# Second-batch tail of the cross-attention kernel: order of the gate, softmax-total and finishing steps on VectorE and GpSimd

A Trainium2 kernel in raw Bass, reviewed for correctness before it was run.

## The reference

~~~python
import numpy as np
import jax
import jax.numpy as jnp
def _softmax(x, axis=-1):
    return jax.nn.softmax(x, axis=axis)
def _gelu(x):
    return jax.nn.gelu(x, approximate=True)
def _silu(x):
    return jax.nn.silu(x)
def _sigmoid(x):
    return jax.nn.sigmoid(x)
def _layernorm(x, axis=-1, eps=1e-05):
    m = jnp.mean(x, axis=axis, keepdims=True)
    v = jnp.var(x, axis=axis, keepdims=True)
    return (x - m) / jnp.sqrt(v + eps)
def _scatter_add(tgt, idx, src, axis=0):
    return tgt.at[idx].add(src)
def _segment_sum(src, seg, n):
    return jax.ops.segment_sum(src, seg, n)
kernel_name = 'mk_xattn_seq_d1_seqx_r4_473709'
def setup_inputs(seed: int=0):
    np.random.seed(seed)
    _w = jnp.asarray
    def _rec_inputs():
        import jax
        import jax.numpy as jnp
        _rk = jax.random.key(seed)
        x = -0.000125 + 0.9999 * jax.random.normal(jax.random.fold_in(_rk, 1), (2, 512, 512), jnp.float32)
        _lenS = 512 - jax.random.randint(jax.random.fold_in(_rk, 7), (2,), 0, max(1, 512 // 4) + 1, jnp.int32)
        _lenS2 = 1024 - jax.random.randint(jax.random.fold_in(_rk, 8), (2,), 0, max(1, 1024 // 4) + 1, jnp.int32)
        _ctx_1024P = jax.random.normal(jax.random.fold_in(_rk, 11), (2, 16, 256), jnp.float32)
        _ctx_1024c = jax.random.dirichlet(jax.random.fold_in(_rk, 511), 0.3 * jnp.ones((16,), jnp.float32), (2, 1024))
        _ctx_1024t = jnp.einsum('bsk,bkd->bsd', _ctx_1024c, _ctx_1024P)
        _ctx_1024t = _ctx_1024t * jax.lax.rsqrt(jnp.mean(jnp.square(_ctx_1024t)) + 1e-12) * 0.953939
        ctx_1024 = 4.13588e-05 + 0.999923 * (_ctx_1024t + 0.3 * jax.random.normal(jax.random.fold_in(_rk, 611), (2, 1024, 256), jnp.float32))
        return (x, ctx_1024)
    x, ctx_1024 = _rec_inputs()
    def _L0_xattn_setup():
        import jax, jax.numpy as jnp
        import numpy as np
        EPS = 1e-06
        def _rmsnorm(x, w):
            var = jnp.mean(jnp.square(x), axis=-1, keepdims=True)
            return x * jax.lax.rsqrt(var + EPS) * w
        key = jax.random.key(seed)
        ks = jax.random.split(key, 6)
        B, N, M = (4, 1024, 512)
        d_model, memory_dim = (512, 256)
        hidden_states = jax.random.normal(ks[0], (B, N, d_model), dtype=jnp.float32)
        memory = jax.random.normal(ks[1], (B, M, memory_dim), dtype=jnp.float32)
        W_mem = jax.random.normal(ks[2], (d_model, memory_dim), dtype=jnp.float32) / np.sqrt(memory_dim)
        W_gate = jax.random.normal(ks[3], (d_model, 2 * d_model), dtype=jnp.float32) / np.sqrt(2 * d_model)
        b_gate = jax.random.normal(ks[4], (d_model,), dtype=jnp.float32) * 0.01
        norm_w = jnp.ones((d_model,), dtype=jnp.float32)
        return {'hidden_states': hidden_states, 'memory': memory, 'W_mem': W_mem, 'W_gate': W_gate, 'b_gate': b_gate, 'norm_w': norm_w}
    _L0_xattn_all = _L0_xattn_setup()
    _L0_xattn_in = {k: v for k, v in _L0_xattn_all.items() if k in ('W_mem', 'W_gate', 'b_gate', 'norm_w')}
    del _L0_xattn_all
    return {'x': x, 'ctx_1024': ctx_1024, 'L0_xattn_W_mem': _L0_xattn_in['W_mem'], 'L0_xattn_W_gate': _L0_xattn_in['W_gate'], 'L0_xattn_b_gate': _L0_xattn_in['b_gate'], 'L0_xattn_norm_w': _L0_xattn_in['norm_w']}
def reference(x, ctx_1024, L0_xattn_W_mem, L0_xattn_W_gate, L0_xattn_b_gate, L0_xattn_norm_w):
    import jax
    import jax.numpy as jnp
    def _L0_xattn_ref(hidden_states, memory, W_mem, W_gate, b_gate, norm_w):
        import jax, jax.numpy as jnp
        import numpy as np
        EPS = 1e-06
        def _rmsnorm(x, w):
            var = jnp.mean(jnp.square(x), axis=-1, keepdims=True)
            return x * jax.lax.rsqrt(var + EPS) * w
        D = hidden_states.shape[-1]
        memory_proj = jnp.einsum('bme,de->bmd', memory, W_mem)
        scores = jnp.einsum('bnd,bmd->bnm', hidden_states, memory_proj) / jnp.sqrt(jnp.float32(D))
        attn = jax.nn.softmax(scores, axis=-1)
        memory_context = jnp.einsum('bnm,bmd->bnd', attn, memory_proj)
        gate_input = jnp.concatenate([hidden_states, memory_context], axis=-1)
        gate = jax.nn.sigmoid(jnp.einsum('bnf,df->bnd', gate_input, W_gate) + b_gate)
        fused = hidden_states + gate * memory_context
        return _rmsnorm(fused, norm_w)
    x = _L0_xattn_ref(x, ctx_1024, L0_xattn_W_mem, L0_xattn_W_gate, L0_xattn_b_gate, L0_xattn_norm_w)
    return x
_drawn_inputs = setup_inputs
def setup_inputs(seed=0):
    import zlib
    import numpy as np
    out = dict(_drawn_inputs(seed))
    spreads = {'L0_xattn_norm_w': (1.0, 0.2)}
    factors = {'L0_xattn_b_gate': 53.777}
    for name, (base, spread) in spreads.items():
        noise = np.random.default_rng([zlib.crc32(name.encode()), seed]).standard_normal(out[name].shape)
        drawn = base * np.exp(spread * noise) if base else spread * noise
        out[name] = jnp.asarray(drawn.astype(out[name].dtype))
    for name, factor in factors.items():
        out[name] = (out[name] * factor).astype(out[name].dtype)
    return out
~~~

## The kernel before

This version passed the check below.

~~~python
import concourse.bass as bass
from concourse import mybir
from contextlib import ExitStack
def xattn_kernel(nc, xT, ctxT, ctxN, w_mem, w_memT, w_gateT, x_rows, b_gate, norm_w, out):
    f32 = mybir.dt.float32
    f32r = mybir.dt.float32r
    ALU = mybir.AluOpType
    ACT = mybir.ActivationFunctionType
    MAX_OF = bass.bass_isa.ReduceOp.max
    SUM_OF = bass.bass_isa.ReduceOp.add
    Q = 32
    P = 128
    B, _, KD, N = xT.shape
    KE, M = ctxT.shape[2:]
    KM = M // P
    D, E = KD * P, KE * P
    T = N // P
    BANK = 512
    SCALE = float(D) ** -0.5
    EPS = 1e-6
    RING = 7
    WARM = 35
    BANKS = 6
    assert N == BANK and D == BANK and M == 2 * BANK and KE == 2 and T == 4
    ctx = ExitStack()
    with ctx:
        def sb(name, shape, dt=f32):
            return ctx.enter_context(nc.sbuf_tensor(name, shape, dt))
        def pair(name, shape):
            return sb(name + "_hi", shape, f32r), sb(name + "_lo", shape, f32r)
        def sem(name):
            return ctx.enter_context(nc.semaphore(name))
        xT_s = pair("xT", [P, B, KD, N])
        ctxT_s = pair("ctxT", [P, KE, M])
        ctxN_s = pair("ctxN", [P, KM, E])
        wm_s = pair("wm", [P, KE, KD, P])
        wmT_s = pair("wmT", [P, KE, D])
        wgT_s = pair("wgT", [P, 2 * KD, D])
        qT_s = pair("qT", [P, KE, N])
        aT_s = [w[:, KD:KD + KE] for w in wgT_s]
        pT_s = pair("pT", [P, KM, N])
        wcT_s = [w[:].rearrange("p c k n -> p c (k n)") for w in wm_s]
        ring = sb("ring", [P, RING, BANK])
        scores_sb = sb("scores_sb", [P, KM, N])
        top = sb("top", [P, N])
        shift = sb("shift", [P, N])
        warm = sb("warm", [P, P], mybir.dt.bfloat16)
        one = sb("one", [P, 1])
        table = sb("table", [P, 1])
        bias = sb("bias", [P, D])
        gain = sb("gain", [P, D])
        xr = sb("xr", [P, 2, D])
        gx = sb("gx", [P, 2, D])
        gate = sb("gate", [P, 2, D])
        res = sb("res", [P, 2, D])
        inv_sum = sb("inv_sum", [P, B * T])
        half_inv = sb("half_inv", [P, B * T])
        mean_sq = sb("mean_sq", [P, B * T + 1])
        rstd = sb("rstd", [P, B * T])
        neg_half = sb("neg_half", [P, 1])
        wide = ctx.enter_context(nc.psum_tensor("wide", [P, BANKS, BANK], f32))
        acc = ctx.enter_context(nc.psum_tensor("acc", [P, 2, BANK], f32))
        blocks = []
        index_of = {}
        def block(key, src, operand, *place):
            hi, lo = (o[(slice(None), *place)] for o in operand)
            index_of[key] = len(blocks)
            blocks.append((src, hi, lo, key))
        def wm_block(c, half):
            ks = slice(half * KD // 2, (half + 1) * KD // 2)
            block(("wm", c, half), w_mem[:, c, ks], wm_s, c, ks)
        def xT_block(b, k):
            block(("xT", b, k), xT[b, :, k], xT_s, b, k)
        def ctxT_block(b, c, h):
            cols = slice(h * BANK, (h + 1) * BANK)
            block(("ctxT", b, c, h), ctxT[b, :, c, cols], ctxT_s, c, cols)
        def ctxN_block(b, j):
            rows = slice(2 * j, 2 * j + 2)
            block(("ctxN", b, j), ctxN[b, :, rows], ctxN_s, rows)
        def wgT_block(k):
            block(("wgT", k), w_gateT[:, k], wgT_s, k)
        wm_block(0, 0)
        xT_block(0, 0)
        xT_block(0, 1)
        wm_block(1, 0)
        wm_block(0, 1)
        xT_block(0, 2)
        xT_block(0, 3)
        wm_block(1, 1)
        for h in range(2):
            for c in range(KE):
                ctxT_block(0, c, h)
        for k in range(KD):
            xT_block(1, k)
        for k in range(KD, 2 * KD):
            wgT_block(k)
        for j in range(KM // 2):
            ctxN_block(0, j)
        for h in range(2):
            for c in range(KE):
                ctxT_block(1, c, h)
        for k in range(KD):
            wgT_block(k)
        for c in range(KE):
            block(("wmT", c), w_memT[:, c], wmT_s, c)
        for j in range(KM // 2):
            ctxN_block(1, j)
        NB = len(blocks)
        LAST = B * T - 1
        HALVES = (slice(0, D // 2), slice(D // 2, D))
        def slot(i):
            hi = blocks[i][1]
            if len(hi.shape) == 2:
                return ring[:, i % RING, 0:hi.shape[1]]
            a, c = hi.shape[1:]
            return ring[:, i % RING, 0:a * c].rearrange("p (a c) -> p a c", a=a)
        ON_DVE = set(range(0, 12)) | {13, 15, 17} | set(range(20, 28))
        HI_ON_DVE = {20, 21}
        dve_hi = [i for i in range(NB) if i in HI_ON_DVE]
        act_hi = [i for i in range(NB) if i not in HI_ON_DVE]
        dve_lo = [i for i in range(NB) if i in ON_DVE]
        pool_lo = [i for i in range(NB) if i not in ON_DVE]
        loaded = [sem(f"loaded{i}") for i in range(NB)]
        vec_loaded = sem("vec_loaded")
        x_loaded = [sem(f"x_loaded{i}") for i in range(2)]
        stored = [sem(f"stored{i}") for i in range(2)]
        warm_set = sem("warm_set")
        one_set = sem("one_set")
        neg_half_set = sem("neg_half_set")
        act_ready = sem("act_ready")
        hi_act = sem("hi_act")
        hi_dve = sem("hi_dve")
        lo_dve = sem("lo_dve")
        lo_pool = sem("lo_pool")
        q_sum = sem("q_sum")
        scores_sum = sem("scores_sum")
        wc_sum = sem("wc_sum")
        a_sum = sem("a_sum")
        gx_sum = sem("gx_sum")
        ga_sum = sem("ga_sum")
        mc_sum = sem("mc_sum")
        q_hi, q_lo = sem("q_hi"), sem("q_lo")
        copied = sem("copied")
        maxed = sem("maxed")
        shift_set = sem("shift_set")
        shifted = sem("shifted")
        exped = sem("exped")
        pT_hi = sem("pT_hi")
        pT_lo = sem("pT_lo")
        summed = sem("summed")
        total_set = sem("total_set")
        total_turned = sem("total_turned")
        wc_hi, wc_lo = sem("wc_hi"), sem("wc_lo")
        a_hi, a_lo = sem("a_hi"), sem("a_lo")
        inv_done = sem("inv_done")
        half_done = sem("half_done")
        gx_done = sem("gx_done")
        arg_done = sem("arg_done")
        tanh_done = sem("tanh_done")
        gated = sem("gated")
        fused = sem("fused")
        ga_half, mc_half = sem("ga_half"), sem("mc_half")
        gated_half, fused_half = sem("gated_half"), sem("fused_half")
        gained, last_gained = sem("gained"), sem("last_gained")
        mean_done = sem("mean_done")
        rstd_done = sem("rstd_done")
        res_done = sem("res_done")
        last_res = sem("last_res")
        def nth_tile(b, t):
            return T * b + t + 1
        def nth_score(b, k):
            return KM * b + k + 1
        def nth_join(b, k):
            return (KM - 1) * b + k
        def nth_chunk(b, c):
            return KE * b + c + 1
        def gx_before(j):
            return {T: (T, T + 1), T + 1: ()}.get(j, (j,))
        uses = [("scores", 0, k) for k in range(KM)] + [("wc", c) for c in range(KE)]
        uses += [("scores", 1, k) for k in range(KM)]
        for j in range(LAST):
            uses += [("gx", n) for n in gx_before(j)] + [("ga", j), ("mc", j)]
        uses += [("gx", LAST)] + [(use, LAST, h) for use in ("ga", "mc") for h in range(2)]
        def bank(*use):
            return uses.index(use) % BANKS
        def wait_bank(eng, *use):
            n = uses.index(use) - BANKS
            if n < 0:
                return
            kind, i = uses[n][0:2]
            if kind == "scores":
                eng.wait_ge(copied, nth_score(i, uses[n][2]))
            else:
                eng.wait_ge({"wc": wc_lo, "gx": gx_done, "ga": arg_done, "mc": gated}[kind],
                            i + 1)
        def wait_hi(eng, i):
            if i in HI_ON_DVE:
                eng.wait_ge(hi_dve, dve_hi.index(i) + 1)
            else:
                eng.wait_ge(hi_act, act_hi.index(i) + 1)
        def wait_lo(eng, i):
            if i in ON_DVE:
                eng.wait_ge(lo_dve, dve_lo.index(i) + 1)
            else:
                eng.wait_ge(lo_pool, pool_lo.index(i) + 1)
        def wait_place(eng, key):
            if key[0:2] == ("ctxT", 1):
                eng.wait_ge(scores_sum, nth_score(0, KM - 1))
            if key[0:2] == ("ctxN", 1):
                eng.wait_ge(a_sum, nth_chunk(0, KE - 1))
        block_ctx = ctx.enter_context(nc.Block())
        @block_ctx.sync
        def _(sp):
            def load_x(j):
                sp.dma_start(xr[:, j % 2], x_rows[j]).then_inc(x_loaded[j % 2], 16)
            for i, (src, _, _, key) in enumerate(blocks):
                if i >= RING:
                    wait_hi(sp, i - RING)
                    wait_lo(sp, i - RING)
                sp.dma_start(slot(i), src).then_inc(loaded[i], 16)
                if key == ("xT", 1, KD - 1):
                    sp.dma_start(bias[:], b_gate.partition_broadcast(P)).then_inc(vec_loaded, 16)
                    sp.dma_start(gain[:], norm_w.partition_broadcast(P)).then_inc(vec_loaded, 16)
                if key == ("wgT", 0):
                    load_x(0)
                    load_x(1)
            for j in range(LAST):
                sp.wait_ge(res_done, j + 1)
                sp.dma_start(out[j], res[:, j % 2]).then_inc(stored[j % 2], 16)
                if j + 2 < B * T:
                    load_x(j + 2)
            sp.wait_ge(last_res, 1)
            sp.dma_start(out[LAST], res[:, LAST % 2]).then_inc(stored[LAST % 2], 16)
            for done in stored:
                sp.wait_ge(done, 16 * B * T // 2)
        @block_ctx.gpsimd
        def _(pool):
            nc.gpsimd.memset(neg_half[:], -0.5).then_inc(neg_half_set, 1)
            def split_lo(i):
                _, hi, lo, key = blocks[i]
                wait_hi(pool, i)
                wait_place(pool, key)
                nc.gpsimd.tensor_tensor(lo, slot(i), hi.bitcast(f32), ALU.subtract).then_inc(lo_pool, 1)
            def maximum(b):
                pool.wait_ge(maxed, nth_join(b, KM - 1))
                if b:
                    pool.wait_ge(total_turned, b)
                nc.gpsimd.partition_all_reduce(shift[:], top[:], P, MAX_OF).then_inc(shift_set, 1)
                pool.wait_ge(shift_set, b + 1)
            def add_probs(b, k):
                pool.wait_ge(exped, nth_score(b, k))
                if k >= 2:
                    pool.wait_ge(summed, nth_join(b, k - 1))
                nc.gpsimd.tensor_tensor(top[:], scores_sb[:, 0] if k == 1 else top[:], scores_sb[:, k],
                                        ALU.add).then_inc(summed, 1)
            def total(b):
                pool.wait_ge(summed, nth_join(b, KM - 1))
                pool.wait_ge(shifted, nth_score(b, KM - 1))
                nc.gpsimd.partition_all_reduce(shift[:], top[:], P, SUM_OF).then_inc(total_set, 1)
            def gain_rows(j):
                pool.wait_ge(fused, j + 1)
                if j == 0:
                    pool.wait_ge(vec_loaded, 32)
                if j >= 2:
                    pool.wait_ge(stored[j % 2], 16 * (j // 2))
                nc.gpsimd.tensor_tensor(res[:, j % 2], gate[:, j % 2], gain[:], ALU.mult)\
                    .then_inc(gained, 1)
            def norm_factor(j):
                pool.wait_ge(mean_done, j + 1 + (j == LAST))
                col = slice(j, j + 1)
                nc.gpsimd.tensor_tensor(rstd[:, col], mean_sq[:, j + (j == LAST):j + (j == LAST) + 1],
                                        neg_half[:], ALU.pow).then_inc(rstd_done, 1)
            for i in (12, 14, 16, 18, 19):
                split_lo(i)
            maximum(0)
            for k in range(1, KM):
                add_probs(0, k)
            total(0)
            for i in range(28, NB):
                split_lo(i)
            maximum(1)
            pool.wait_ge(neg_half_set, 1)
            add_probs(1, 1)
            for j in range(T):
                gain_rows(j)
                norm_factor(j)
                for k in range(2 * j + 2, min(2 * j + 4, KM)):
                    add_probs(1, k)
            total(1)
            for j in range(T, LAST):
                gain_rows(j)
                norm_factor(j)
            norm_factor(LAST)
        @block_ctx.scalar
        def _(act):
            act.wait_ge(one_set, 1)
            nc.scalar.activation(table[:], one[:], ACT.Exp).then_inc(act_ready, 1)
            def split_hi(*ids):
                for i in ids:
                    _, hi, _, key = blocks[i]
                    act.wait_ge(loaded[i], 16)
                    wait_place(act, key)
                    nc.scalar.activation(hi, slot(i), ACT.Copy).then_inc(hi_act, 1)
            def query_hi(b, c):
                act.wait_ge(q_sum, nth_chunk(b, c))
                if b:
                    act.wait_ge(scores_sum, nth_score(b - 1, KM - 1))
                nc.scalar.activation(qT_s[0][:, c], acc[:, c], ACT.Copy, scale=SCALE).then_inc(q_hi, 1)
            def copy_scores(b, k):
                act.wait_ge(scores_sum, nth_score(b, k))
                if b:
                    act.wait_ge(pT_lo, nth_score(b - 1, k))
                    act.wait_ge(summed, nth_join(b - 1, max(k, 1)))
                nc.scalar.activation(scores_sb[:, k], wide[:, bank("scores", b, k)], ACT.Copy)\
                    .then_inc(copied, 1)
            def probabilities(b, k):
                act.wait_ge(shifted, nth_score(b, k))
                nc.scalar.activation(scores_sb[:, k], scores_sb[:, k], ACT.Exp).then_inc(exped, 1)
                act.wait_ge(exped, nth_score(b, k))
                if b and k == 0:
                    act.wait_ge(a_sum, nth_chunk(b - 1, KE - 1))
                nc.scalar.activation(pT_s[0][:, k], scores_sb[:, k], ACT.Copy).then_inc(pT_hi, 1)
            def weight_hi(c):
                act.wait_ge(wc_sum, c + 1)
                nc.scalar.activation(wcT_s[0][:, c], wide[:, bank("wc", c)], ACT.Copy).then_inc(wc_hi, 1)
            def attended_hi(b, c):
                act.wait_ge(a_sum, nth_chunk(b, c))
                if b:
                    act.wait_ge(mc_sum, nth_tile(b - 1, T - 1))
                nc.scalar.activation(aT_s[0][:, c], acc[:, c], ACT.Copy).then_inc(a_hi, 1)
            def gate_tanh(j):
                act.wait_ge(arg_done, j + 1)
                nc.scalar.activation(gate[:, j % 2], gate[:, j % 2], ACT.Tanh, scale=0.5)\
                    .then_inc(tanh_done, 1)
            def normalize(j):
                act.wait_ge(gained, j + 1)
                act.wait_ge(rstd_done, j + 1)
                nc.scalar.activation(res[:, j % 2], res[:, j % 2], ACT.Copy,
                                     scale=rstd[:, j:j + 1]).then_inc(res_done, 1)
            split_hi(0, 1, 2, 3, 4, 5, 6, 7, 8, 9)
            query_hi(0, 0)
            split_hi(10)
            query_hi(0, 1)
            split_hi(11, 12, 13)
            for k in range(KM):
                copy_scores(0, k)
                if k < 6:
                    split_hi(14 + k)
            split_hi(22, 23)
            query_hi(1, 0)
            split_hi(24, 25, 26)
            query_hi(1, 1)
            split_hi(27, 28)
            probabilities(0, 0)
            probabilities(0, 1)
            split_hi(29)
            probabilities(0, 2)
            weight_hi(0)
            probabilities(0, 3)
            probabilities(0, 4)
            weight_hi(1)
            probabilities(0, 5)
            split_hi(30)
            probabilities(0, 6)
            split_hi(31)
            probabilities(0, 7)
            split_hi(32, 33)
            attended_hi(0, 0)
            attended_hi(0, 1)
            for k in range(KM):
                copy_scores(1, k)
                if k < 4:
                    split_hi(34 + k)
            gate_tanh(0)
            probabilities(1, 0)
            probabilities(1, 1)
            for j in range(1, T - 1):
                probabilities(1, 2 * j)
                gate_tanh(j)
                normalize(j - 1)
                probabilities(1, 2 * j + 1)
            probabilities(1, KM - 2)
            probabilities(1, KM - 1)
            gate_tanh(T - 1)
            normalize(T - 2)
            attended_hi(1, 0)
            attended_hi(1, 1)
            normalize(T - 1)
            for j in range(T, LAST):
                gate_tanh(j)
                if j < LAST - 1:
                    normalize(j)
            for h, cols in enumerate(HALVES):
                act.wait_ge(arg_done, LAST + h + 1)
                nc.scalar.activation(gate[:, LAST % 2, cols], gate[:, LAST % 2, cols], ACT.Tanh, scale=0.5)\
                    .then_inc(tanh_done, 1)
            normalize(LAST - 1)
        @block_ctx.vector
        def _(dve):
            nc.vector.memset(warm[:].bitcast(mybir.dt.uint32), 0).then_inc(warm_set, 1)
            nc.vector.memset(one[:], 1.0).then_inc(one_set, 1)
            def split(*ids):
                for i in ids:
                    _, hi, _, key = blocks[i]
                    dve.wait_ge(loaded[i], 16)
                    wait_place(dve, key)
                    nc.vector.tensor_copy(hi, slot(i)).then_inc(hi_dve, 1)
                split_lo(*ids)
            def split_lo(*ids):
                for i in ids:
                    _, hi, lo, key = blocks[i]
                    wait_hi(dve, i)
                    wait_place(dve, key)
                    nc.vector.tensor_tensor(lo, slot(i), hi.bitcast(f32), ALU.subtract).then_inc(lo_dve, 1)
            def query_lo(b, c):
                dve.wait_ge(q_hi, nth_chunk(b, c))
                nc.vector.scalar_tensor_tensor(out=qT_s[1][:, c], in0=acc[:, c], scalar=SCALE,
                                               in1=qT_s[0][:, c].bitcast(f32), op0=ALU.mult,
                                               op1=ALU.subtract).then_inc(q_lo, 1)
            def running_max(b, k):
                dve.wait_ge(copied, nth_score(b, k))
                if k == 1:
                    if b:
                        dve.wait_ge(inv_done, b * P // Q)
                else:
                    dve.wait_ge(maxed, nth_join(b, k - 1))
                nc.vector.tensor_tensor(top[:], scores_sb[:, k],
                                        scores_sb[:, 0] if k == 1 else top[:], ALU.max).then_inc(maxed, 1)
            def shift_scores(b, k):
                dve.wait_ge(shift_set, b + 1)
                dve.wait_ge(copied, nth_score(b, k))
                nc.vector.tensor_tensor(scores_sb[:, k], scores_sb[:, k], shift[:], ALU.subtract)\
                    .then_inc(shifted, 1)
            def probs_lo(b, k):
                dve.wait_ge(pT_hi, nth_score(b, k))
                nc.vector.tensor_tensor(pT_s[1][:, k], scores_sb[:, k], pT_s[0][:, k].bitcast(f32),
                                        ALU.subtract).then_inc(pT_lo, 1)
            def weight_lo(c):
                dve.wait_ge(wc_hi, c + 1)
                nc.vector.tensor_tensor(wcT_s[1][:, c], wide[:, bank("wc", c)], wcT_s[0][:, c].bitcast(f32),
                                        ALU.subtract).then_inc(wc_lo, 1)
            def attended_lo(b, c):
                dve.wait_ge(a_hi, nth_chunk(b, c))
                nc.vector.tensor_tensor(aT_s[1][:, c], acc[:, c], aT_s[0][:, c].bitcast(f32),
                                        ALU.subtract).then_inc(a_lo, 1)
            def inverses(b):
                cols = slice(T * b, T * b + T)
                dve.wait_ge(total_set, b + 1)
                nc.vector.transpose(top[:], shift[:]).then_inc(total_turned, 1)
                dve.wait_ge(total_turned, b + 1)
                by_tile = top[:].rearrange("p (t n) -> p t n", t=T)
                for q in range(P // Q):
                    rows = slice(q * Q, (q + 1) * Q)
                    nc.vector.reciprocal(inv_sum[rows, cols], by_tile[rows, :, q * Q]).then_inc(inv_done, 1)
                dve.wait_ge(inv_done, (b + 1) * P // Q)
                nc.vector.tensor_scalar(half_inv[:, cols], inv_sum[:, cols], 0.5, None, ALU.mult)\
                    .then_inc(half_done, 1)
            def gate_x(b, t):
                j = T * b + t
                if j == 0:
                    dve.wait_ge(vec_loaded, 32)
                dve.wait_ge(gx_sum, j + 1)
                nc.vector.tensor_tensor(gx[:, j % 2], wide[:, bank("gx", j)], bias[:], ALU.add)\
                    .then_inc(gx_done, 1)
            def gate_arg(b, t):
                j = T * b + t
                dve.wait_ge(gx_done, j + 1)
                dve.wait_ge(ga_sum, j + 1)
                if j >= 2:
                    dve.wait_ge(gained, j - 1)
                    dve.wait_ge(mean_done, j - 1)
                nc.vector.scalar_tensor_tensor(out=gate[:, j % 2], in0=wide[:, bank("ga", j)],
                                               scalar=inv_sum[:, j:j + 1], in1=gx[:, j % 2],
                                               op0=ALU.mult, op1=ALU.add).then_inc(arg_done, 1)
            def gated_context(b, t):
                j = T * b + t
                dve.wait_ge(tanh_done, j + 1)
                dve.wait_ge(mc_sum, j + 1)
                nc.vector.scalar_tensor_tensor(out=gate[:, j % 2], in0=gate[:, j % 2], scalar=1.0,
                                               in1=wide[:, bank("mc", j)], op0=ALU.add,
                                               op1=ALU.mult).then_inc(gated, 1)
            def fuse(b, t):
                j = T * b + t
                dve.wait_ge(gated, j + 1)
                dve.wait_ge(half_done, b + 1)
                dve.wait_ge(x_loaded[j % 2], 16 * (j // 2 + 1))
                nc.vector.scalar_tensor_tensor(out=gate[:, j % 2], in0=gate[:, j % 2],
                                               scalar=half_inv[:, j:j + 1], in1=xr[:, j % 2],
                                               op0=ALU.mult, op1=ALU.add).then_inc(fused, 1)
            def mean_square(j):
                dve.wait_ge(fused, j + 1)
                nc.vector.tensor_tensor_reduce(gx[:, j % 2], gate[:, j % 2], gate[:, j % 2], 1.0 / D, EPS,
                                               ALU.mult, ALU.add, mean_sq[:, j:j + 1]).then_inc(mean_done, 1)
            def finish(b, t):
                gated_context(b, t)
                fuse(b, t)
                mean_square(T * b + t)
            def finish_last():
                n = LAST % 2
                dve.wait_ge(gx_done, LAST + 1)
                dve.wait_ge(gained, LAST - 1)
                for h, cols in enumerate(HALVES):
                    dve.wait_ge(ga_half, h + 1)
                    nc.vector.scalar_tensor_tensor(out=gate[:, n, cols],
                                                   in0=wide[:, bank("ga", LAST, h), cols],
                                                   scalar=inv_sum[:, LAST:], in1=gx[:, n, cols],
                                                   op0=ALU.mult, op1=ALU.add).then_inc(arg_done, 1)
                dve.wait_ge(x_loaded[n], 16 * (LAST // 2 + 1))
                def gated_half_row(h, cols):
                    dve.wait_ge(tanh_done, LAST + h + 1)
                    dve.wait_ge(mc_half, h + 1)
                    nc.vector.scalar_tensor_tensor(out=gate[:, n, cols], in0=gate[:, n, cols],
                                                   scalar=1.0, in1=wide[:, bank("mc", LAST, h), cols],
                                                   op0=ALU.add, op1=ALU.mult).then_inc(gated_half, 1)
                def fused_half_row(h, cols):
                    dve.wait_ge(gated_half, h + 1)
                    nc.vector.scalar_tensor_tensor(out=gate[:, n, cols], in0=gate[:, n, cols],
                                                   scalar=half_inv[:, LAST:], in1=xr[:, n, cols],
                                                   op0=ALU.mult, op1=ALU.add).then_inc(fused_half, 1)
                def mean_half(h, cols, start):
                    dve.wait_ge(fused_half, h + 1)
                    if h:
                        dve.wait_ge(mean_done, LAST + 1)
                    nc.vector.tensor_tensor_reduce(gx[:, n, cols], gate[:, n, cols], gate[:, n, cols],
                                                   1.0 / D, start, ALU.mult, ALU.add,
                                                   mean_sq[:, LAST + h:LAST + h + 1]).then_inc(mean_done, 1)
                gated_half_row(0, HALVES[0])
                fused_half_row(0, HALVES[0])
                gated_half_row(1, HALVES[1])
                mean_half(0, HALVES[0], EPS)
                fused_half_row(1, HALVES[1])
                mean_half(1, HALVES[1], mean_sq[:, LAST:LAST + 1])
                dve.wait_ge(stored[n], 16 * (LAST // 2))
                nc.vector.tensor_tensor(res[:, n], gate[:, n], gain[:], ALU.mult).then_inc(last_gained, 1)
                dve.wait_ge(last_gained, 1)
                dve.wait_ge(rstd_done, LAST + 1)
                nc.vector.tensor_scalar(res[:, n], res[:, n], rstd[:, LAST:], None, ALU.mult)\
                    .then_inc(last_res, 1)
            split_lo(0, 1, 2, 3, 4, 5, 6, 7, 8, 9)
            query_lo(0, 0)
            split_lo(10)
            query_lo(0, 1)
            split_lo(11, 13)
            running_max(0, 1)
            running_max(0, 2)
            split_lo(15)
            running_max(0, 3)
            split_lo(17)
            running_max(0, 4)
            split(20)
            running_max(0, 5)
            split(21)
            running_max(0, 6)
            running_max(0, 7)
            split_lo(22, 23)
            query_lo(1, 0)
            split_lo(24, 25)
            query_lo(1, 1)
            shift_scores(0, 0)
            shift_scores(0, 1)
            shift_scores(0, 2)
            split_lo(26)
            probs_lo(0, 0)
            shift_scores(0, 3)
            probs_lo(0, 1)
            shift_scores(0, 4)
            weight_lo(0)
            probs_lo(0, 2)
            shift_scores(0, 5)
            probs_lo(0, 3)
            shift_scores(0, 6)
            probs_lo(0, 4)
            weight_lo(1)
            shift_scores(0, 7)
            probs_lo(0, 5)
            probs_lo(0, 6)
            probs_lo(0, 7)
            split_lo(27)
            attended_lo(0, 0)
            attended_lo(0, 1)
            inverses(0)
            for k in range(1, KM):
                running_max(1, k)
            gate_x(0, 0)
            gate_arg(0, 0)
            shift_scores(1, 0)
            shift_scores(1, 1)
            finish(0, 0)
            for t in range(1, T - 1):
                probs_lo(1, 2 * t - 2)
                gate_x(0, t)
                shift_scores(1, 2 * t)
                gate_arg(0, t)
                probs_lo(1, 2 * t - 1)
                shift_scores(1, 2 * t + 1)
                finish(0, t)
            probs_lo(1, KM - 4)
            shift_scores(1, KM - 2)
            gate_x(0, T - 1)
            shift_scores(1, KM - 1)
            gate_arg(0, T - 1)
            probs_lo(1, KM - 3)
            probs_lo(1, KM - 2)
            probs_lo(1, KM - 1)
            finish(0, T - 1)
            attended_lo(1, 0)
            attended_lo(1, 1)
            for t in range(T - 1):
                gate_x(1, t)
                if t == 0:
                    inverses(1)
                gate_arg(1, t)
                finish(1, t)
            gate_x(1, T - 1)
            finish_last()
        @block_ctx.tensor
        def _(pe):
            HI, LO = 0, 1
            PASSES = ((HI, HI), (HI, LO), (LO, HI))
            def keep_warm(n):
                for _ in range(n):
                    nc.tensor.matmul(wide[:, BANKS - 1, 0:P], warm[:], warm[:], start=True, stop=True)
            def product(psum, terms, done):
                n = 0
                for left, right in PASSES:
                    for stationary, moving, wait in terms:
                        if (left, right) == (HI, HI) and wait is not None:
                            wait(HI)
                        if (left, right) == (HI, LO) and wait is not None:
                            wait(LO)
                        last = nc.tensor.matmul(psum, stationary(left), moving(right), start=(n == 0),
                                                stop=(n == 3 * len(terms) - 1))
                        n += 1
                last.then_inc(done, 1)
            def input_wait(key):
                def wait(half):
                    if half == HI:
                        wait_hi(pe, index_of[key])
                    else:
                        wait_lo(pe, index_of[key])
                return wait
            def queries(b, c, ks):
                if b and ks[0] == 0:
                    pe.wait_ge(q_lo, nth_chunk(b - 1, c))
                for k in ks:
                    wm_i, xT_i = index_of["wm", c, 2 * k // KD], index_of["xT", b, k]
                    for left, right in ((HI, HI), (LO, HI), (HI, LO)):
                        if (left, right) == (HI, HI):
                            wait_hi(pe, wm_i)
                            wait_hi(pe, xT_i)
                        elif left == LO:
                            wait_lo(pe, wm_i)
                        else:
                            wait_lo(pe, xT_i)
                        last = nc.tensor.matmul(acc[:, c], wm_s[left][:, c, k], xT_s[right][:, b, k],
                                                start=(k == 0 and (left, right) == (HI, HI)),
                                                stop=(k == KD - 1 and (left, right) == (HI, LO)))
                if ks[-1] == KD - 1:
                    last.then_inc(q_sum, 1)
            def scores(b, *ks):
                for c in range(KE):
                    for k in ks:
                        if c == 0:
                            wait_bank(pe, "scores", b, k)
                        i = index_of["ctxT", b, c, k * P // BANK]
                        first = k * P % BANK == 0
                        for left, right in ((HI, HI), (LO, HI), (HI, LO)):
                            if (left, right) == (HI, HI) and first:
                                wait_hi(pe, i)
                                pe.wait_ge(q_hi, nth_chunk(b, c))
                            if left == LO and first:
                                wait_lo(pe, i)
                            if right == LO and first:
                                pe.wait_ge(q_lo, nth_chunk(b, c))
                            last = nc.tensor.matmul(wide[:, bank("scores", b, k)],
                                                    ctxT_s[left][:, c, k * P:(k + 1) * P],
                                                    qT_s[right][:, c],
                                                    start=(c == 0 and (left, right) == (HI, HI)),
                                                    stop=(c == KE - 1 and right == LO))
                        if c == KE - 1:
                            last.then_inc(scores_sum, 1)
            def gate_weights(c):
                wait_bank(pe, "wc", c)
                product(wide[:, bank("wc", c)],
                        [(lambda s, k=k: wm_s[s][:, c, k], lambda s, k=k: wgT_s[s][:, KD + k],
                          input_wait(("wgT", KD + k))) for k in range(KD)], wc_sum)
            def attended(b):
                if b == 0:
                    pe.wait_ge(q_lo, nth_chunk(1, KE - 1))
                else:
                    pe.wait_ge(a_lo, nth_chunk(b - 1, KE - 1))
                for k in range(KM):
                    ctx_i = index_of["ctxN", b, k // 2]
                    for left, right in ((HI, HI), (LO, HI), (HI, LO)):
                        if (left, right) == (HI, HI):
                            wait_hi(pe, ctx_i)
                            pe.wait_ge(pT_hi, nth_score(b, k))
                        elif left == LO:
                            wait_lo(pe, ctx_i)
                        else:
                            pe.wait_ge(pT_lo, nth_score(b, k))
                        for c in range(KE):
                            last = nc.tensor.matmul(acc[:, c], ctxN_s[left][:, k, c * P:(c + 1) * P],
                                                    pT_s[right][:, k],
                                                    start=(k == 0 and (left, right) == (HI, HI)),
                                                    stop=(k == KM - 1 and right == LO))
                            if k == KM - 1 and right == LO:
                                last.then_inc(a_sum, 1)
            def gate_from_x(b, t):
                j = T * b + t
                wait_bank(pe, "gx", j)
                rows = slice(t * P, (t + 1) * P)
                product(wide[:, bank("gx", j)],
                        [(lambda s, k=k: xT_s[s][:, b, k, rows], lambda s, k=k: wgT_s[s][:, k],
                          input_wait(("wgT", k)) if j == 0 else None) for k in range(KD)], gx_sum)
            def from_attended(b, t):
                j = T * b + t
                rows = slice(t * P, (t + 1) * P)
                if t == 0:
                    pe.wait_ge(a_lo, nth_chunk(b, KE - 1))
                if j == 0:
                    pe.wait_ge(wc_lo, KE)
                whole = slice(0, D)
                for use, weights, done, done_half in (("ga", wcT_s, ga_sum, ga_half),
                                                      ("mc", wmT_s, mc_sum, mc_half)):
                    for h, cols in enumerate(HALVES if j == LAST else (whole,)):
                        key = (use, j, h) if j == LAST else (use, j)
                        wait_bank(pe, *key)
                        product(wide[:, bank(*key), cols],
                                [(lambda s, c=c: aT_s[s][:, c, rows], lambda s, c=c: weights[s][:, c, cols],
                                  input_wait(("wmT", c)) if j == 0 and use == "mc" else None)
                                 for c in range(KE)], done_half if j == LAST else done)
            pe.wait_ge(warm_set, 1)
            keep_warm(WARM)
            halves = (range(0, KD // 2), range(KD // 2, KD))
            for ks in halves:
                for c in range(KE):
                    queries(0, c, ks)
            scores(0, 0, 1, 2)
            for k in range(3, KM):
                scores(0, k)
            queries(1, 0, range(KD))
            queries(1, 1, range(KD))
            gate_weights(0)
            gate_weights(1)
            attended(0)
            for k in range(KM):
                scores(1, k)
            for j in range(B * T):
                if j == T:
                    attended(1)
                for n in gx_before(j):
                    gate_from_x(n // T, n % T)
                from_attended(j // T, j % T)
def kernel(x, ctx_1024, L0_xattn_W_mem, L0_xattn_W_gate, L0_xattn_b_gate, L0_xattn_norm_w):
    import numpy as np
    import concourse.bacc as bacc
    from concourse.bass_utils import run_bass_kernel_spmd
    P = 128
    x, mem, wm, wg = (np.asarray(a) for a in (x, ctx_1024, L0_xattn_W_mem, L0_xattn_W_gate))
    B, N, D = x.shape
    M, E = mem.shape[1:]
    KD, KE, KM = D // P, E // P, M // P
    arrays = {
        "xT": x.reshape(B, N, KD, P).transpose(0, 3, 2, 1),
        "ctxT": mem.reshape(B, M, KE, P).transpose(0, 3, 2, 1),
        "ctxN": mem.reshape(B, KM, P, E).transpose(0, 2, 1, 3),
        "w_mem": wm.reshape(KD, P, KE, P).transpose(1, 2, 0, 3),
        "w_memT": wm.reshape(D, KE, P).transpose(2, 1, 0),
        "w_gateT": wg.reshape(D, 2 * KD, P).transpose(2, 1, 0),
        "x_rows": x.reshape(B * N // P, P, D),
        "b_gate": np.asarray(L0_xattn_b_gate),
        "norm_w": np.asarray(L0_xattn_norm_w),
    }
    arrays = {name: np.ascontiguousarray(a) for name, a in arrays.items()}
    nc = bacc.Bacc("TRN2", target_bir_lowering=False, num_devices=1)
    args = [nc.dram_tensor(name, a.shape, mybir.dt.from_np(a.dtype), kind="ExternalInput").ap()
            for name, a in arrays.items()]
    out = nc.dram_tensor("out", (B * N // P, P, D), mybir.dt.float32, kind="ExternalOutput").ap()
    xattn_kernel(nc, *args, out)
    r = run_bass_kernel_spmd(nc, [arrays], core_ids=[0])
    return r.results[0]["out"].reshape(B, N, D)
~~~

## The change

The change shortens the second batch's tail by moving work ahead of the steps that wait on ScalarE. GpSimd computes the second softmax total before it serves row tile 3. VectorE takes the inverses at once and then adds the bias for tile t+1 before it finishes tile t, so that the `gx` PSUM bank is released sooner and the tanh wait is filled. Because `gate_x` now runs a tile ahead, the `mean_done` wait that protects the two-slot `gx` buffer moves from `gate_arg` into `gate_x`.

~~~diff
--- before.py
+++ after.py
@@ -280,15 +280,15 @@
                 split_lo(i)
             maximum(1)
             pool.wait_ge(neg_half_set, 1)
             add_probs(1, 1)
-            for j in range(T):
+            for j in range(T - 1):
                 gain_rows(j)
                 norm_factor(j)
-                for k in range(2 * j + 2, min(2 * j + 4, KM)):
+                for k in (2 * j + 2, 2 * j + 3):
                     add_probs(1, k)
             total(1)
-            for j in range(T, LAST):
+            for j in range(T - 1, LAST):
                 gain_rows(j)
                 norm_factor(j)
             norm_factor(LAST)
         @block_ctx.scalar
@@ -458,8 +458,10 @@
             def gate_x(b, t):
                 j = T * b + t
                 if j == 0:
                     dve.wait_ge(vec_loaded, 32)
+                if j >= 2:
+                    dve.wait_ge(mean_done, j - 1)
                 dve.wait_ge(gx_sum, j + 1)
                 nc.vector.tensor_tensor(gx[:, j % 2], wide[:, bank("gx", j)], bias[:], ALU.add)\
                     .then_inc(gx_done, 1)
             def gate_arg(b, t):
@@ -467,9 +469,8 @@
                 dve.wait_ge(gx_done, j + 1)
                 dve.wait_ge(ga_sum, j + 1)
                 if j >= 2:
                     dve.wait_ge(gained, j - 1)
-                    dve.wait_ge(mean_done, j - 1)
                 nc.vector.scalar_tensor_tensor(out=gate[:, j % 2], in0=wide[:, bank("ga", j)],
                                                scalar=inv_sum[:, j:j + 1], in1=gx[:, j % 2],
                                                op0=ALU.mult, op1=ALU.add).then_inc(arg_done, 1)
             def gated_context(b, t):
@@ -604,15 +605,14 @@
             probs_lo(1, KM - 1)
             finish(0, T - 1)
             attended_lo(1, 0)
             attended_lo(1, 1)
+            inverses(1)
+            gate_x(1, 0)
             for t in range(T - 1):
-                gate_x(1, t)
-                if t == 0:
-                    inverses(1)
                 gate_arg(1, t)
+                gate_x(1, t + 1)
                 finish(1, t)
-            gate_x(1, T - 1)
             finish_last()
         @block_ctx.tensor
         def _(pe):
             HI, LO = 0, 1
~~~

## The check

The check is the build for the chip, then a run in the instruction-level simulator with its race detector on. The run must end, and the outputs must be finite and agree with the reference within bounds. The ways it can end:

A. it passes
B. a data race: two accesses to the same memory (SBUF, PSUM or DRAM) that nothing orders, a PSUM bank conflict among them
C. a semaphore race: a wait that different increments can meet, or an increment or clear that is not ordered with a wait and can change what the wait sees
D. deadlock or hang: instructions wait on each other for ever, whether the build finds the cycle, the simulator stops, or the run times out
E. NaN or inf turns up in an output or on the way
F. wrong values: finite, but they differ from the reference by more than the check allows
G. a read of memory that was never written or still holds another tile's data, or an access out of bounds
H. the build refuses the kernel: no space, an operand or instruction that the hardware rules do not allow, or a check of the builder such as low-precision accumulation
I. the chip stops the program with an error

## The review, before the run

**Deadlock from running `gate_x` ahead.** This is the main risk. VectorE now runs inverses(1), x4, arg4, x5, finish4, arg5, x6, finish5, arg6, x7, finish6, `finish_last`. TensorE runs gx4, gx5, ga4, mc4, ga5, mc5, gx6, ga6, mc6, gx7, then the halves of tile 7.

In `uses`, gx4 is entry 30, gx5 31, ga4 32, mc4 33, ga5 34, mc5 35, gx6 36, ga6 37, mc6 38, gx7 39, and the halves are 40 to 43. With six banks:
- x5 needs gx5, which TensorE issues before ga4. gx5 waits for ga2.
- x6 needs gx6. Before it, ga5 waits for `arg_done` 4 and mc5 for `gated` 4. gx6 itself waits for `gx_done` 5 (x4). All come before x6.
- x7 needs gx7. ga6 waits for `gx_done` 6 (x5), mc6 for `arg_done` 5, and gx7 for `gated` 5 (finish4). All come before x7.
- The halves wait for `arg_done` 6, `gated` 6, `gx_done` 7 and `arg_done` 7. All are met before `finish_last`.

No step waits on a finish that VectorE has postponed behind it.

**`gx` slots.** `gate_x(j)` overwrites `gx[:, j % 2]`, last read by `gate_arg(j-2)` and last written by `mean_square(j-2)`. The new `dve.wait_ge(mean_done, j - 1)` requires that `mean_square(j-2)` has completed, and that follows its `gate_arg` through `arg_done`, tanh and `gated`. x5 waits for 4, x6 for 5 and x7 for 6, each already issued. `finish(j)` in between writes only the other slot.

**`gate` slots.** `gate_arg(j)` must follow the reads in `mean_square(j-2)` and `gain_rows(j-2)`. `gained >= j - 1` stays. The `mean_done` wait is now in `gate_x(j)`, always earlier on the same queue. For tile 7, x7's wait for 6 covers `mean_square(5)`, and `finish_last` waits for `gained` 6.

**GpSimd order.** Before, j = 3 had an empty `add_probs` range. Now j = 0, 1, 2 give k = 2..7, so with k = 1 `summed` still reaches 14 before `total(1)`. `total(1)` overwrites `shift` after `shifted` 16 and reads `top` after `summed` 14.

It no longer waits for tile 3 to be fused. It needs no such wait, since neither buffer is touched there. `gain_rows` and `norm_factor` still run j = 0..6 in order, then `norm_factor(LAST)`, so `gained` and `rstd_done` keep their meaning.

**`inverses(1)` first.** It waits for `total_set` 2. That needs `add_probs(1, 7)`, hence finish(0, 2), and exponentials that ScalarE issues before `gate_tanh(3)`. None depends on gx4. It writes `top` only after the reduction that read it. `inv_done` 8 is waited for before `gate_arg(1, 0)` reads `inv_sum`, and `half_done` 2 guards `fuse`.

**ScalarE and stores.** `normalize(3)` needs `gained` 4. `gain_rows(3)` itself waits only for `fused` 4 and `stored[1]` 16. Tiles 4, 5 and 6 need stores of tiles 2, 3 and 4, and the last row needs tile 5's store. Each depends on an earlier `normalize`. `gate_tanh(5)` follows `normalize(4)`, which needs finish4, and VectorE issues finish4 before it waits for tanh 6.

**PSUM.** Bank assignment and waits are unchanged. Moving `gate_x` ahead of the previous tile's finish releases its `gx` bank sooner. The six `wide` banks and two `acc` banks still fill PSUM's eight.

**Semaphore meaning.** `gx_done`, `arg_done`, `mean_done` and `gated` are each incremented by VectorE alone, in tile order. No wait can be met by the wrong increment.

**Build, memory and numerics.** No new operand, shape, dtype or buffer. Values and arithmetic order are unchanged.

**Least trust:** `gate_x(1, t + 1)` before `finish(1, t)`, above all x7. gx7 reuses mc4's bank while finish6 is still pending; it holds because `gated` 5 comes from finish4, two tiles earlier.

Chances: A 93%, B 3%, C 1%, D 2%, E 0.2%, F 0.4%, G 0.2%, H 0.1%, I 0.1%.

Forecast: A.

## The result

The version passed the check.

## An earlier try

An earlier version of this change failed with a data race:

~~~text
RaceCondition: Single-core race (core 0)
WRITE(gx) without proper synchronization with prior op WRITE(gx) which is DVE instruction #125, but this WRITE is only synchronized with DVE instructions through #124.
Prior Instruction I-862 : DVE TENSOR_TENSOR_REDUCE wait:S[fused]>=5 out=[dt.float32@gx_set:[[1024, 128], [1, 512]], dt.float32@mean_sq_set+4:[[9, 128], [1, 1]]] in=[dt.float32@gate_set:[[1024, 128], [1, 512]], dt.float32@gate_set:[[1024, 128], [1, 512]], 0.000001, 0.001953125] isa_opcode=174 verify=True op_name=TENSOR_TENSOR_REDUCE rd1_en=True subdim=0 shape=CustomDveShape.TTSS imm2=0.0 row=1 perf_max=0 stateful=False 
Current Instruction I-869 : DVE TensorTensor wait:S[gx_sum]>=7 out=[dt.float32@gx_set:[[1024, 128], [1, 512]]] in=[dt.float32@wide_set:[[3072, 128], [1, 512]], dt.float32@bias_set:[[512, 128], [1, 512]]] op=AluOpType.add  update:S[gx_done]++1
~~~

From that version to this one:

~~~diff
--- before.py
+++ after.py
@@ -459,6 +459,8 @@
                 j = T * b + t
                 if j == 0:
                     dve.wait_ge(vec_loaded, 32)
+                if j >= 2:
+                    dve.wait_ge(mean_done, j - 1)
                 dve.wait_ge(gx_sum, j + 1)
                 nc.vector.tensor_tensor(gx[:, j % 2], wide[:, bank("gx", j)], bias[:], ALU.add)\
                     .then_inc(gx_done, 1)
@@ -468,7 +470,6 @@
                 dve.wait_ge(ga_sum, j + 1)
                 if j >= 2:
                     dve.wait_ge(gained, j - 1)
-                    dve.wait_ge(mean_done, j - 1)
                 nc.vector.scalar_tensor_tensor(out=gate[:, j % 2], in0=wide[:, bank("ga", j)],
                                                scalar=inv_sum[:, j:j + 1], in1=gx[:, j % 2],
                                                op0=ALU.mult, op1=ALU.add).then_inc(arg_done, 1)
~~~

## Which parts matter

Each of these was run through the same check:

- the change without its part at lines 284 to 290 (from `for j in range(T):`) of the kernel before: passed the check
- the change without its part at lines 462 to 462 (from `dve.wait_ge(gx_sum, j + 1)`) of the kernel before: failed with a data race ("RaceCondition: Single-core race (core 0) / WRITE(gx) without proper synchronization with prior op WRITE(gx) which is DVE instruction #125, but this WRITE is only synchronized with DVE instructions through #124. / Prior Instruction I-859 : DVE TENSOR_TENSOR_REDUCE wait:S[fused]>=5 out=[dt.float32@gx_set:[[1024, 128], [1, 512]], dt.float32@mean_sq_set+4:[[9, 128], [1, 1]]] in=[dt.float32@gate_set:[[1024, 128], [1, 512]], dt.float32@gate_set:[[1024, 128], [1, 512]], 0.000001, 0.001953125] isa_opcode=174 verify=True op_name=TENSOR_TENSOR_REDUCE rd1_en=True s")
- the change without its part at lines 471 to 471 (from `dve.wait_ge(mean_done, j - 1)`) of the kernel before: passed the check

## Why

**The `gx` slots decide.** `gx` has two slots. `mean_square(j)` throws its full-width product into `gx[:, j % 2]`, and `gate_x(j + 2)` overwrites the same slot. Both are VectorE instructions, so the hazard is a write after a write on one engine, and the race detector wants a wait for it.

Before the change, the order of the queue supplied that wait by accident. `gate_x(1, 2)`, tile 6, came after `finish(1, 1)`. The last instruction of that finish is `mean_square(5)`, which waits with `dve.wait_ge(fused, j + 1)` for 6. `fuse(5)` makes that increment, and it stands after `mean_square(4)` in VectorE's queue. A wait on the later instruction covered the earlier one.

The new loop calls `gate_x(1, t + 1)` before `finish(1, t)`. At t = 1 tile 6's `gate_x` comes before `finish(1, 1)`, and that cover is gone. The newest VectorE increment waited for by then is `fused` 5, from `fuse(4)`. It stands directly before `mean_square(4)`.

The earlier try shows this. The prior write waits for `fused` >= 5, which is j = 4. The current write waits for `gx_sum` >= 7, which is j = 6. The tool calls the prior write #125 and finds the later one synchronized only through #124.

In that try the `mean_done` wait meant to guard the `gx` slot stood in `gate_arg`. `gate_arg(5)` asked for 4, which is `mean_square(3)`. `gate_arg(6)` asked for the right 5, but after `gate_x(6)` had written. The passing version puts `dve.wait_ge(mean_done, j - 1)` ahead of the write: tile 6 waits for 5 and tile 7 for 6.

**Runs with parts left out.** Without the wait in `gate_x`, the same race comes back. With the old wait also kept in `gate_arg`, the check passes, and the version itself passes without it, so that second wait is redundant. `gate_x(j)` always precedes `gate_arg(j)` or `finish_last` on the same queue, so its wait also covers `mean_square(j - 2)`'s reads of `gate`. GpSimd's reads keep their own wait, `dve.wait_ge(gained, j - 1)`.

**GpSimd order.** With the old loop restored there, the check still passes. Moving `total(1)` ahead of tile 3 is therefore not needed for correctness. The counts agree: in both forms `add_probs` covers k = 1 to 7, and tiles are served in order.

**PSUM and deadlock.** The `uses` list is unchanged, and the run ended. For tile 7, `gate_x(1, 3)` precedes `finish(1, 2)` on VectorE. TensorE's gx7 is use 39 and takes the bank of use 33, mc4, so it waits for `gated` 5. `finish(1, 0)` gives that, and it stands before `gate_x(1, 3)`. A lookahead of two tiles would, by reading, put `gate_x(1, 2)` ahead of `finish(1, 0)`, whose `mean_square(4)` gives the `mean_done` 5 it waits for, so that wait could not be met; not run.

**Not settled.** Each failing message shows one race, at tile 6. By reading, tile 7's `gate_x` has the same gap without the guard, while tile 5's is covered by the waits inside `inverses(1)`; neither has a run of its own. The VectorE reorder was not left out alone. Whether the unguarded race changes any number, and whether the change saves time, no run shows.

## On a chip

Neither the pass nor the race report shows that the unguarded order would go wrong on silicon. The Trainium skill's "VectorE: DVE Perf Modes" measures stale reads after a write on the same engine without a semaphore, but nothing shown measures two writes from one VectorE queue.

## The review in hindsight

The forecast was right. The deciding step was the `gx` paragraph: "The new `dve.wait_ge(mean_done, j - 1)` requires that `mean_square(j-2)` has completed", with 4, 5 and 6 worked out for tiles 5, 6 and 7. The runs show that this line separates pass from race. The review also saw that the removed wait in `gate_arg` was covered by the earlier one on the same queue, and that GpSimd's new order kept its counts; both agree with the runs.

One real weakness is the ranking. Deadlock came first, and the least-trusted place was tile 7's `gate_x` because gx7 reuses mc4's bank. The fragile thing at that same place was the `gx` slot, where one line less is a race at tile 6. The review did not say why the old `gate_arg` wait had been enough before: the `fused` wait in the following tile's `mean_square` covered the slot. Reading that would have put the slot first.

## What to carry to other kernels

When an instruction is moved earlier on its own engine, list the waits it used to stand behind, including those that belong to other instructions, and check which of them it still follows. On VectorE a scratch output that nobody reads still counts as a write, and the next VectorE write to that slot needs a wait that covers it or an explicit drain between the two. Check that the wait stands before the first instruction that reuses the slot; a wait in the later `gate_arg` failed here.
